# A change to a kernel

A Trainium2 kernel in raw Bass. Each change is traced through the code before it is run; then its result is given, and at the end why.

## The inputs

The reference program's inputs, by name, type and shape:

~~~text
x: float32 [1024, 512]
src: int32 [17408]
dst: int32 [17408]
L0_gnn_W: float32 [512, 512]
L0_gnn_b: float32 [512]
L0_gnn_diffusion_weights: float32 [4]
L0_ffn_Wg: float32 [512, 64]
L0_ffn_bg: float32 [64]
L0_ffn_W1: float32 [64, 512, 256]
L0_ffn_b1: float32 [64, 256]
L0_ffn_W2: float32 [64, 256, 512]
L0_ffn_b2: float32 [64, 512]
L0_ffn_gamma: float32 [512]
L0_ffn_beta: float32 [512]
L1_gnn_W1: float32 [512, 1024]
L1_gnn_att_src1: float32 [8, 128]
L1_gnn_att_dst1: float32 [8, 128]
L1_gnn_b1: float32 [1024]
L1_gnn_W2: float32 [1024, 512]
L1_gnn_att_src2: float32 [8, 64]
L1_gnn_att_dst2: float32 [8, 64]
L1_gnn_b2: float32 [512]
L1_ffn_Wr: float32 [512, 8]
L1_ffn_br: float32 [8]
L1_ffn_W1: float32 [8, 512, 256]
L1_ffn_b1: float32 [8, 256]
L1_ffn_W2: float32 [8, 256, 512]
L1_ffn_b2: float32 [8, 512]
~~~

## The kernel

This version passes the check below. Parts that the changes do not touch are left out, as marked.

~~~python
from contextlib import ExitStack
import concourse.bass as bass
from concourse import mybir
ALU = mybir.AluOpType
ACT = mybir.ActivationFunctionType
F32 = mybir.dt.float32
F32R = mybir.dt.float32r
BF16 = mybir.dt.bfloat16
F16 = mybir.dt.float16
I32 = mybir.dt.int32
U32 = mybir.dt.uint32
X = mybir.AxisListType.X
RMAX = bass.bass_isa.ReduceOp.max
P = 128
KIB = 1024
NEG = -1.0e30
LN_EPS = 1e-5
NEG_SLOPE = 0.2
def build(nc, ins, out):
    x_d, src_d, dst_d = ins["x"], ins["src"], ins["dst"]
    N, D = x_d.shape
    E = src_d.shape[0]
    NT = N // P
    KD = D // P
# ... lines 25 to 29 left out
    HEADS, CH1 = ins["L1_gnn_att_src1"].shape
# ... lines 31 to 35 left out
    EQ = E // EP
    assert E % EP == 0 and EQ <= P and N == 8 * P
    ctx = ExitStack()
    with ctx:
        used = []
        def sem(name):
            used.append(nc.alloc_semaphore(name))
            return used[-1]
# ... lines 44 to 49 left out
        def place(name, shape, dt, at):
            return nc.alloc_sbuf_tensor_at(name, shape, dt, offset=BASE + at)
# ... lines 52 to 54 left out
        PS = ctx.enter_context(nc.psum_tensor("PS", [P, 8, 512], F32))
        x = place("x_res", [P, NT, D], F32, 0)
        xln = place("xln", [P, NT, D], F32, 16 * KIB)
        xT = place("xT", [P, KD, N], F32, 32 * KIB)
# ... lines 59 to 61 left out
        ident = place("ident", [P, P], F32, 98 * KIB)
        onesb = place("onesb", [P, P], BF16, 98 * KIB + 512)
        before = place("before", [P, P], BF16, 98 * KIB + 768)
        zerob = place("zerob", [P, 512], BF16, 99 * KIB)
# ... lines 66 to 83 left out
        def bcast(v, n):
            return v.rearrange("(o n) -> o n", o=1).to_broadcast([P, n])
# ... lines 86 to 91 left out
        def layernorm(name, src, xln, xT, loaded=None):
# ... lines 93 to 99 left out
                    def link(ins):
                        n[0] += 1
                        ins.then_inc(s_chain, 1)
                        dve.wait_ge(s_chain, n[0])
# ... lines 104 to 159 left out
        rows = place("rows", [1, 6, NT], F32, 206 * KIB + 256)
# ... lines 161 to 177 left out
        with nc.Block() as block:
# ... lines 179 to 187 left out
            def _(pool):
                n = [0]
                def link(ins):
                    n[0] += 1
                    ins.then_inc(s_chp, 1)
                    pool.wait_ge(s_chp, n[0])
# ... lines 194 to 208 left out
                for t in range(NT):
                    own = slice(t * P, (t + 1) * P)
# ... lines 211 to 214 left out
            def _(dve):
                n = [0]
                def link(ins):
                    n[0] += 1
                    ins.then_inc(s_chain, 1)
                    dve.wait_ge(s_chain, n[0])
# ... lines 221 to 258 left out
                def scales():
# ... lines 260 to 265 left out
                    dve.scalar_tensor_tensor(nmr[:], mv[:, :, 0], -1.0, rs[:], ALU.mult, ALU.mult).then_inc(s_rs, 1)
# ... lines 267 to 271 left out
                for t in range(NT):
                    first = dve.value_load(rowi[0:1, 0, t:t + 1], min_val=0, max_val=NT * EQ)
# ... lines 274 to 292 left out
                for i in range(NT):
                    own = slice(i * P, (i + 1) * P)
# ... lines 295 to 304 left out
            def _(act):
                def turned_x(t):
                    act.wait_ge(s_xt, t + 1)
                    act.copy(by_tile(xT, t), PS[:, 4, :].rearrange("p (k n) -> p k n", k=KD)).then_inc(s_xtm, 1)
# ... lines 309 to 316 left out
                for t in range(NT):
                    act.activation(xln[:, t, :], x[:, t, :], ACT.Identity, bias=nmr[:, t:t + 1],
                                   scale=rs[:, t:t + 1]).then_inc(s_norm, 1)
                for t in range(NT):
# ... lines 321 to 323 left out
                    act.activation(mask[:, t, :], PS[:, 2 * (t % 2):2 * (t % 2) + 2, :].rearrange("p a n -> p (a n)"),
                                   ACT.Relu, bias=far[:], scale=NEG).then_inc(s_mask, 1)
# ... lines 326 to 332 left out
                    act.copy(hi_x[:, t, :], PS[:, 5, :]).then_inc(s_hi0, 1)
# ... lines 334 to 339 left out
            def _(pe):
# ... lines 341 to 375 left out
                for t in range(NT):
                    first = pe.value_load(rowi[0:1, 0, t:t + 1], min_val=0, max_val=NT * EQ)
# ... lines 378 to 409 left out
        s_sum, s_cur, s_hi, s_lo, s_acc = (sem("gnn_" + k) for k in ("sum", "cur", "hi", "lo", "acc"))
        s_chain = sem("gnn_chain")
        s_one, s_ln, s_none, s_log = (sem("gnn_" + k) for k in ("one", "ln", "none", "log"))
        with nc.Block() as block:
# ... lines 414 to 439 left out
            def _(act):
                for i in range(1, STEPS + 1):
                    for t in range(NT):
# ... lines 443 to 446 left out
                        act.activation(cur[:, n % 2, :], PS[:, n % 2, :], ACT.Copy,
                                       scale=rinv[:, t:t + 1]).then_inc(s_cur, 1)
# ... lines 449 to 453 left out
                        if i < STEPS:
                            act.copy(hi[(i + 1) % 2][:, t, :], cur[:, n % 2, :]).then_inc(s_hi, 1)
            @block.vector
            def _(dve):
                n_link = [0]
                def link(ins):
                    n_link[0] += 1
                    ins.then_inc(s_chain, 1)
                    dve.wait_ge(s_chain, n_link[0])
                def logs(s):
                    dve.wait_ge(s_ln, s + 1)
                    dve.wait_ge(s_none, s + 1)
                    dve.scalar_tensor_tensor(CT[:, s, :], least1[:, s % 2, :], 1 / (1 - NEG_SLOPE), CT[:, s, :],
                                             ALU.mult, ALU.add).then_inc(s_log, 1)
                for i in range(1, STEPS + 1):
                    for t in range(NT):
# ... lines 470 to 472 left out
                        if i == 1:
                            link(dve.tensor_scalar(acc[:, t, :], hi_x[:, t, :].bitcast(F32), wdiff[:, 0:1], None,
                                                   ALU.mult))
                            own = acc[:, t, :].rearrange("p (k n) -> p k n", k=KD)
# ... lines 477 to 484 left out
                        else:
                            dve.wait_ge(s_hi, n + 1)
                            dve.tensor_tensor(lo[(i + 1) % 2][:, t, :], cur[:, n % 2, :],
                                              hi[(i + 1) % 2][:, t, :].bitcast(F32), ALU.subtract).then_inc(s_lo, 1)
# ... lines 489 to 491 left out
        def routing(name, X0, K, logits_w, bias_d, b2_d, flat, NB, xs, xln, xT, sb, prefetch):
            s_w, s_log, s_logm, s_exp, s_pick = (sem(f"{name}_{k}") for k in ("w", "logits", "moved", "exp", "pick"))
            s_rank, s_pos, s_jt, s_sc, s_behind = (sem(f"{name}_{k}") for k in ("rank", "pos", "jtab", "scattered", "behind"))
            s_chain, s_lead, s_gate = sem(name + "_chain"), sem(name + "_lead"), sem(name + "_gate")
            s_sw = sem(name + "_sw")
            s_tw, s_twm, s_ready = sem(name + "_tw"), sem(name + "_twm"), sem(name + "_ready")
# ... lines 498 to 500 left out
            first, more, off, offo, nbi = sb["first"], sb["more"], sb["off"], sb["offo"], sb["nbi"]
            G, MG, pos, posi, offi = sb["G"], sb["MG"], sb["pos"], sb["posi"], sb["offi"]
            jtab, c0, c1, own, owni, start, starti = (
# ... lines 504 to 507 left out
            with nc.Block() as block:
                @block.sync
                def _(sp):
                    sp.dma_start(wg[:], logits_w.rearrange("(k p) n -> p k n", p=P)).then_inc(s_w, 16)
                    sp.dma_start(bg[:], bcast(bias_d, X0)).then_inc(s_w, 16)
                    sp.dma_start(b2s[:], b2_d).then_inc(s_w, 16)
# ... lines 514 to 526 left out
                def _(pe):
                    pe.wait_ge(s_w, 48)
# ... lines 529 to 542 left out
                    pe.matmul(PS[:, 4, 0:X0], onesb[:], zerob[:, 0:X0], start=True, stop=True).then_inc(s_rank, 1)
# ... lines 544 to 548 left out
                def _(act):
# ... lines 550 to 557 left out
                    act.copy(swT[:], PS[0:X0, 6:8, :].rearrange("p a n -> p (a n)")).then_inc(s_twm, 1)
                @block.vector
                def _(dve):
                    n = [0]
                    def link(ins):
                        n[0] += 1
                        ins.then_inc(s_chain, 1)
                        dve.wait_ge(s_chain, n[0])
                    dve.wait_ge(s_w, 48)
                    for t in range(NT):
# ... lines 568 to 574 left out
                        dve.tensor_scalar(nm[:, t:t + 1], nm[:, t:t + 1], -1.0, None, ALU.mult).then_inc(s_ready, 1)
# ... lines 576 to 641 left out
                    rows = cnt if flat else more
# ... lines 643 to 666 left out
        def router_buffers(tag, X0, K, NB, flat, at, scratch=None):
# ... lines 668 to 680 left out
            for group in (names, passing):
                if group is passing:
                    made["end"] = at
                    at = at if scratch is None else scratch
# ... lines 685 to 698 left out
        def load_weights(sp, W1_d, W2_d, one, j, s_w):
            sp.dma_start(w1r[:, j, :, :], W1_d[one].rearrange("o (k p) h -> p (o k) h", p=P)).then_inc(s_w[j], 16)
            sp.dma_start(w2r[:, j, :, :], W2_d[one].rearrange("o (k p) h -> p (o k) h", p=P)).then_inc(s_w[j], 16)
# ... lines 702 to 720 left out
        def wait(eng, s, v):
            if not isinstance(v, int) or v > 0:
                eng.wait_ge(s, v)
# ... lines 724 to 736 left out
        def attention_vectors(pool):
            s_wc, s_att, s_prod = [sem("v_w0"), sem("v_w1")], sem("v_att"), sem("v_prod")
            parts = [(ins[f"L1_gnn_W{n}"], ins[f"L1_gnn_att_src{n}"], ins[f"L1_gnn_att_dst{n}"], v, k, c)
# ... lines 740 to 746 left out
            for i, (W_d, src, dst, v, k, c) in enumerate(parts):
# ... lines 748 to 757 left out
                for a in range(2):
                    pool.tensor_tensor(prod[:], wc[:, i % 2, :], attc[:, a, :], ALU.mult).then_inc(s_prod, 1)
# ... lines 760 to 774 left out
        def experts(tag, blocks, table, W1_d, W2_d, b1_d, xs, ys, rows, loop, s_w, fetched, owner=None,
# ... lines 776 to 778 left out
            s_clear = sem(tag + "_clear")
# ... lines 780 to 789 left out
            s_xg = [sem(f"{tag}_xg{j}") for j in range(4)]
            s_ys = sem(tag + "_ys")
            s_t, s_tm, s_h, s_hm, s_y, s_ym = (sem(tag + "_" + k) for k in ("t", "tm", "h", "hm", "y", "ym"))
            s_hh, s_hl, s_wh, s_wl = (sem(f"{tag}_{k}") for k in ("hh", "hl", "wh", "wl"))
            s_b1, s_b1t, s_b1m = (sem(tag + "_" + k) for k in ("b1", "b1t", "b1m"))
# ... lines 795 to 798 left out
            with nc.Block() as block:
# ... lines 800 to 806 left out
                def _(sp):
                    sp.dma_start(b1s[0:NX, :], b1_d).then_inc(s_b1, 16)
                    def body(e, g, j, last):
                        wait(sp, s_y, e - 3)
# ... lines 811 to 817 left out
                def _(pe):
                    pe.wait_ge(s_b1, 16)
                    for c in range(HC):
                        mm = pe.transpose(PS[:, 6, c * NX:(c + 1) * NX], b1s[0:NX, c * P:(c + 1) * P],
                                          ident[0:NX, 0:NX])
                    mm.then_inc(s_b1t, 1)
                    def turn(e, g, j):
                        pe.wait_ge(s_xg[j], (g + 1) * (16 if counts is None else 32))
                        wait(pe, s_tm, e - 1)
                        for k in range(KD):
                            mm = pe.transpose(PS[:, j % 2, k * P:(k + 1) * P], xg[:, j, k * P:(k + 1) * P], ident[:])
                        mm.then_inc(s_t, 1)
                    def hidden(e, g, j):
                        pe.wait_ge(s_w[j], (g + 1) * 32)
                        pe.wait_ge(s_tm, e + 1)
                        wait(pe, s_hm, e - 1)
# ... lines 834 to 837 left out
                        mm.then_inc(s_h, 1)
                    def output(e, j):
                        pe.wait_ge(s_hl, e + 1)
                        pe.wait_ge(s_wl, e + 1)
                        wait(pe, s_ym, e - 1)
# ... lines 843 to 857 left out
                def _(act):
                    act.wait_ge(s_b1t, 1)
                    act.copy(b1T[:, :, 0:NX], PS[:, 6, 0:HC * NX].rearrange("p (c e) -> p c e", c=HC)).then_inc(s_b1m, 1)
                    act.wait_ge(s_b1m, 1)
                    def body(e, g, j, last):
                        col = expert(act, e)
                        act.wait_ge(s_h, e + 1)
                        wait(act, s_y, e - 1)
# ... lines 866 to 868 left out
                        a.then_inc(s_hm, 1)
                        act.wait_ge(s_hm, e + 1)
                        act.copy(hTh[:, j % 2, :, :], hT[:, j % 2, :, :]).then_inc(s_hh, 1)
# ... lines 872 to 875 left out
                    def upper(e, g, j):
                        act.wait_ge(s_w[j], (g + 1) * 32)
                        wait(act, s_y, e - 1)
                        act.copy(w2h[:, j % 2, :, :], w2r[:, j, :, :]).then_inc(s_wh, 1)
                    def store(e, j):
                        e = e if isinstance(e, int) else within(act.snap(e), 0, blocks - 1)
                        row = first_row(act, table, e, rows)
                        act.wait_ge(s_ym, e + 1)
                        wait(act, s_ys, 16 * (e + 1))
# ... lines 885 to 891 left out
                def _(dve):
                    def turned(e, j):
                        dve.wait_ge(s_t, e + 1)
                        wait(dve, s_h, e - 1)
                        dve.tensor_copy(xgT[:, j % 2, :, :].rearrange("p k n -> p (k n)"), PS[:, j % 2, :]
                                        ).then_inc(s_tm, 1)
                    def moved(e, g, j):
                        dve.wait_ge(s_y, e + 1)
                        wait(dve, s_ys, 16 * (e - 2))
                        dve.tensor_copy(yo[:, j, :], PS[:, 4 + j % 2, :]).then_inc(s_ym, 1)
                    def lower(e, g, j):
                        dve.wait_ge(s_wh, e + 1)
                        dve.tensor_tensor(w2l[:, j % 2, :, :], w2r[:, j, :, :], w2h[:, j % 2, :, :].bitcast(F32),
                                          ALU.subtract).then_inc(s_wl, 1)
                    turned(0, 0)
                    lower(0, 0, 0)
                    def body(e, g, j, last):
                        if not last:
                            turned(e + 1, (j + 1) % 4)
                        if not (isinstance(e, int) and e == 0):
                            moved(e - 1, g if j else g - 1, (j + 3) % 4)
                        dve.wait_ge(s_hh, e + 1)
                        dve.tensor_tensor(hTl[:, j % 2, :, :], hT[:, j % 2, :, :], hTh[:, j % 2, :, :].bitcast(F32),
                                          ALU.subtract).then_inc(s_hl, 1)
# ... lines 916 to 918 left out
                    moved(blocks - 1, (blocks - 1) // 4, (blocks - 1) % 4)
        phase()
        experts("x0", NX0, offi, ins["L0_ffn_W1"], ins["L0_ffn_W2"], ins["L0_ffn_b1"], xs_dram[0], ys_dram[0],
# ... lines 922 to 925 left out
        s_next, s_w, s_xg, s_ys = (sem("x1_" + k) for k in ("next", "w", "xg", "ys"))
        s_t, s_tm, s_h, s_hm, s_y, s_ym = (sem("x1_" + k) for k in ("t", "tm", "h", "hm", "y", "ym"))
        with nc.Block() as block:
            def each(eng, body):
                more = eng.value_load(owni[0:1, NO0:NO0 + 1], min_val=0, max_val=NO0)
                with eng.If(more > 0):
                    with eng.Fori(0, more) as j:
                        eng.wait_ge(s_next, j + 1)
                        body(j)
            @block.sync
            def _(sp):
                def body(j):
# ... lines 938 to 940 left out
                    sp.dma_start(w1r[:, 0, :, :], ins["L0_ffn_W1"][bass.ds(e, 1)].rearrange(
                        "o (k p) h -> p (o k) h", p=P)).then_inc(s_w, 16)
                    sp.dma_start(w2r[:, 0, :, :], ins["L0_ffn_W2"][bass.ds(e, 1)].rearrange(
                        "o (k p) h -> p (o k) h", p=P)).then_inc(s_w, 16)
# ... lines 945 to 951 left out
            def _(pe):
                def body(j):
                    pe.wait_ge(s_xg, (j + 1) * 16)
                    for k in range(KD):
                        mm = pe.transpose(PS[:, 0, k * P:(k + 1) * P], xg[:, 0, k * P:(k + 1) * P], ident[:])
                    mm.then_inc(s_t, 1)
                    pe.wait_ge(s_w, (j + 1) * 32)
# ... lines 959 to 963 left out
                    mm.then_inc(s_h, 1)
                    pe.wait_ge(s_hm, j + 1)
# ... lines 966 to 971 left out
            def _(act):
                def body(j):
                    e = act.value_load(owni[0:1, bass.ds(j, 1)], min_val=0, max_val=NX0 - 1)
                    act.wait_ge(s_h, j + 1)
# ... lines 976 to 978 left out
                    a.then_inc(s_hm, 1)
# ... lines 980 to 994 left out
        s_yb, s_gb = [sem(f"c0_yb{j}") for j in range(4)], sem("c0_gb")
        s_bias, s_sum, s_stat, s_sqrt, s_chain = (sem("c0_" + k) for k in ("bias", "sum", "stat", "sqrt", "chain"))
        s_scale, s_norm, s_beta, s_scaled = (sem("c0_" + k) for k in ("scale", "norm", "beta", "scaled"))
        with nc.Block() as block:
            @block.sync
            def _(sp):
                sp.dma_start(gamma[:], bcast(ins["L0_ffn_gamma"], D)).then_inc(s_gb, 16)
                sp.dma_start(beta[:], bcast(ins["L0_ffn_beta"], D)).then_inc(s_gb, 16)
# ... lines 1003 to 1021 left out
            def _(act):
# ... lines 1023 to 1025 left out
                for t in range(NT):
                    act.activation(o0[:, t, :], o0[:, t, :], ACT.Identity, bias=shift[:, t:t + 1],
                                   scale=rs[:, t:t + 1]).then_inc(s_norm, 1)
            @block.vector
            def _(dve):
                n = [0]
                def link(ins):
                    n[0] += 1
                    ins.then_inc(s_chain, 1)
                    dve.wait_ge(s_chain, n[0])
                top = r0["top"]
                for t in range(NT):
# ... lines 1038 to 1040 left out
                    link(dve.scalar_tensor_tensor(o0[:, t, :], yb[:, t % 4, 0, :], top[:, t, 0:1], o0[:, t, :],
                                                  ALU.mult, ALU.add))
                    dve.scalar_tensor_tensor(o0[:, t, :], yb[:, t % 4, 1, :], top[:, t, 1:2], o0[:, t, :],
                                             ALU.mult, ALU.add).then_inc(s_sum, 1)
# ... lines 1045 to 1051 left out
                link(dve.tensor_tensor(tq[:], tq[:], ve[:], ALU.mult))
                link(dve.tensor_tensor(tq[:], tq[:], sq[:], ALU.add))
                link(dve.tensor_scalar(tq[:], tq[:], 0.5, None, ALU.mult))
                link(dve.reciprocal(rs[:], tq[:]))
                dve.scalar_tensor_tensor(shift[:], mv[:, :, 0], -1.0, rs[:], ALU.mult, ALU.mult).then_inc(s_scale, 1)
                dve.wait_ge(s_gb, 32)
                dve.wait_ge(s_beta, NT)
                for t in range(NT + 1):
                    if t < NT:
                        dve.wait_ge(s_norm, t + 1)
                        dve.tensor_tensor(o0[:, t, :], o0[:, t, :], gamma[:], ALU.mult).then_inc(s_scaled, 1)
                    if t:
                        dve.wait_ge(s_scaled, t)
                        last = dve.tensor_tensor(x[:, t - 1, :], x[:, t - 1, :], o0[:, t - 1, :], ALU.add)
                link(last)
        x2T = place("x2T", [P, KF, N], F32, 16 * KIB)
        ab = place("ab", [P, NT, 2 * HEADS], F32, 96 * KIB + 768)
        as02 = place("as02", [P, NT, HEADS], F32, 97 * KIB + 256)
        b1T2 = place("b1T2", [P, HEADS], F32, 97 * KIB + 512)
        dn = place("dn", [P, 12], F32, 97 * KIB + 544)
        rd = place("rd", [P, 12], F32, 97 * KIB + 608)
# ... lines 1073 to 1082 stand in the diff
        adb = place("adb", [P, 2, N], F32, 185 * KIB)
        qb = place("qb", [P, 2, N], F32, 193 * KIB)
        o1 = place("o1", [P, 9, CH1], F32, 201 * KIB)
        def wide(first_bank):
            return PS[:, first_bank:first_bank + 2, :].rearrange("p a n -> p (a n)")
        def attend(tag, KI, CH, xT, W, W_d, v, h, bias_d, adr, qdr, final):
            F = HEADS * CH
            FH = F // 2
            PER = min(512 // (CH + 1), 4)
# ... lines 1092 to 1109 stand in the diff
            s_bias, s_relu, s_sum, s_all, s_exp, s_O, s_ev, s_tr, s_xm, s_chain = (
                sem(f"{tag}_{k}") for k in ("bias", "relu", "sum", "scores", "exp", "O", "ev", "tr", "xm", "chain"))
            s_oT, s_z, s_ze, s_ln = (sem(f"{tag}_{k}") for k in ("oT", "z", "ze", "ln"))
            with nc.Block() as block:
                @block.sync
                def _(sp):
                    for half in range(2):
                        sp.dma_start(W[half][:], W_d.rearrange(
                            "(k p) n -> p k n", p=P)[:, :, half * FH:(half + 1) * FH]).then_inc(s_w[half], 16)
                    if not final:
                        with nc.allow_non_contiguous_dma(reason="one value per head and partition"):
                            sp.dma_start(b1T2[:], bias_d.rearrange("(h c) -> c h", c=CH)).then_inc(s_bias, 16)
                    sp.wait_ge(s_am, 1)
                    sp.dma_start(adr, aTs[:]).then_inc(s_row, 16)
                    sp.wait_ge(s_row, 16)
# ... lines 1125 to 1157 stand in the diff
                    def exp(k):
                        hd, s = k // NT, k % NT
                        act.wait_ge(s_all, k + 1)
                        wait(act, s_O, k - PR + 1)
                        act.activation(PT[:, k % PR, :], am[:, k % RING, :], ACT.Exp, bias=as02[:, s, hd:hd + 1],
                                       scale=1 - NEG_SLOPE).then_inc(s_exp, 1)
                    def moved(hd):
                        act.wait_ge(s_O, NT * hd + NT)
                        wait(act, s_tr, hd)
                        act.copy(oT[:], PS[0:CH + 1, 0:2, :].rearrange("p a n -> p (a n)")).then_inc(s_oT, 1)
                    def out(hd, half):
# ... lines 1169 to 1194 stand in the diff
                        if not final and s == 1 and hd >= 2:
                            out(hd - 2, 1)
                    if not final:
                        out(HEADS - 2, 1)
                        out(HEADS - 1, 0)
                        out(HEADS - 1, 1)
                    else:
                        moved(HEADS - 1)
# ... lines 1203 to 1205 left out
                                           accum_out=sq[:, t:t + 1]).then_inc(s_ze, 1)
                            act.wait_ge(s_ze, t + 1)
                        act.activation(ve[:], sq[:], ACT.Ln).then_inc(s_ln, 1)
                @block.vector
                def _(dve):
                    def link(ins, n, s=s_chain):
                        ins.then_inc(s, 1)
                        dve.wait_ge(s, n)
# ... lines 1214 to 1231 stand in the diff
                        dve.tensor_tensor(am[:, k % RING, :], RELU, am[:, k % RING, :], ALU.add).then_inc(s_all, 1)
                    def normed(hd):
                        if final:
                            dve.wait_ge(s_tr, hd + 1)
                        else:
                            dve.wait_ge(s_O, NT * hd + NT)
                        bank = 2 if final else 0
                        O = PS[:, bank:bank + NBK, 0:PER * (CH + 1)].rearrange("p b (t c) -> p b t c", c=CH + 1)
                        link(dve.tensor_scalar(dn[:, 0:NBK * PER].rearrange("p (b t) -> p b t", t=PER), O[:, :, :, CH],
                                               1e-16, None, ALU.add), 2 * hd + 1)
                        link(dve.reciprocal(rd[:, 0:NBK * PER], dn[:, 0:NBK * PER]), 2 * hd + 2)
                        scale = rd[:, 0:NBK * PER].rearrange("p (b t) -> p b t", t=PER).unsqueeze(3).to_broadcast(
                            [P, NBK, PER, CH])
                        if final:
                            dst = zo[:, :, hd * CH:(hd + 1) * CH]
# ... lines 1247 to 1276 stand in the diff
                            n += 2
                            link(dve.tensor_tensor(zo[:, t, :], zo[:, t, :], bias[:], ALU.add), n - 1)
                            link(dve.tensor_reduce(dn[:, 0:1], zo[:, t, :], X, ALU.max), n)
                            dve.tensor_scalar(nmt[:, t:t + 1], dn[:, 0:1], -1.0, None, ALU.mult).then_inc(s_z, 1)
                            dve.wait_ge(s_z, t + 1)
                        dve.wait_ge(s_ln, 1)
                        link(dve.tensor_tensor(ve[:], ve[:], nmt[:], ALU.subtract), n + 1)
                        for t in range(NT):
                            last = dve.scalar_tensor_tensor(x[:, t, :], zo[:, t, :], ve[:, t:t + 1], x[:, t, :],
                                                            ALU.subtract, ALU.add)
                        link(last, n + 2)
                @block.tensor
                def _(pe):
                    for half in range(2):
                        for k in range(KI):
                            mm = pe.matmul(PS[0:2 * HEADS, 4 + half, :], v[:, k, :], xT[:, k, half * 512:(half + 1) * 512],
                                           start=(k == 0), stop=(k == KI - 1))
                    mm.then_inc(s_a, 1)
                    pe.wait_ge(s_am, 1)
                    for t in range(NT):
                        mm = pe.transpose(PS[:, 3, t * 2 * HEADS:(t + 1) * 2 * HEADS], aTs[:, t * P:(t + 1) * P],
                                          ident[0:2 * HEADS, 0:2 * HEADS])
# ... lines 1299 to 1328 stand in the diff
                                           PT[:, (NT * hd + s) % PR, half * 512:(half + 1) * 512], start=(s == 0),
                                           stop=(s == NT - 1))
                        mm.then_inc(s_O, 1)
# ... lines 1332 to 1384 stand in the diff
        W1t = [place(f"W1t{j}", [P, KD, F1 // 2], F32, at * KIB) for j, at in ((0, 16), (1, 177))]
        phase()
        attend("a1", KD, CH1, xT, W1t, ins["L1_gnn_W1"], v1, h1, ins["L1_gnn_b1"], a_dram[0], q_dram[0], False)
        h2 = place("h2", [P, NT, HEADS, CH2 + 1], F32, 112 * KIB)
        W2t = [place(f"W2t{j}", [P, KF, HEADS * CH2 // 2], F32, at * KIB) for j, at in ((0, 129), (1, 177))]
        phase()
        attend("a2", KF, CH2, x2T, W2t, ins["L1_gnn_W2"], v2, h2, ins["L1_gnn_b2"], a_dram[1], q_dram[1], True)
# ... lines 1392 to 1398 left out
        routing("rt1", NX1, 1, ins["L1_ffn_Wr"], ins["L1_ffn_br"], ins["L1_ffn_b2"], True, NB1,
                xs_dram[1], xln3, xT3, r1, lambda sp: None)
        def straight(eng, body):
# ... lines 1402 to 1404 left out
        experts("x2", NB1, r1["starti"], ins["L1_ffn_W1"], ins["L1_ffn_W2"], ins["L1_ffn_b1"], xs_dram[1],
# ... lines 1406 to 1408 left out
        s_zb, s_bias, s_sum, s_add, s_out = [sem(f"f_zb{t}") for t in range(NT)], sem("f_bias"), sem("f_sum"), sem("f_add"), sem("f_out")
        with nc.Block() as block:
# ... lines 1411 to 1427 left out
            def _(dve):
                for t in range(NT):
# ... lines 1430 to 1433 left out
                    dve.scalar_tensor_tensor(x[:, t, :], zb[:, t, :], r1["gate"][:, t:t + 1], x[:, t, :],
                                             ALU.mult, ALU.add).then_inc(s_add, 1)
_NAMES = ["x", "src", "dst", "L0_gnn_W", "L0_gnn_b", "L0_gnn_diffusion_weights", "L0_ffn_Wg", "L0_ffn_bg",
# ... lines 1437 to 1453 left out
~~~

## The check

Each version is built for the chip and then run in the instruction-level simulator with its race detector on. The run must end, and the outputs must be finite and agree with the reference within bounds. A version can fail by a data race, a semaphore race, a deadlock, NaN or inf, wrong values, a read of memory that it has not written, or a refusal by the build. The simulator fills memory that was never written with NaN and refuses most reads of bytes that still belong to an earlier tile.

## Change 1, to the kernel above

~~~diff
--- before.py
+++ after.py
@@ -1073,10 +1073,14 @@
         spare = place("spare", [P, HEADS], F32, 97 * KIB + 672)
         mrow = place("mrow", [P, 2, NT], F32, 97 * KIB + 704)
         zx = place("zx", [P, NT], F32, 97 * KIB + 768)
+        zy = place("zy", [P, NT], F32, 97 * KIB + 864)
         q4 = place("q4", [P, 2, NT], F32, 97 * KIB + 800)
         RING = 4
         PR = 4
         aTs = place("aTs", [2 * HEADS, N], F32, 102 * KIB)
+        a3 = place("a3", [P, N], BF16, 110 * KIB)
+        sel = place("sel", [P, 2 * HEADS], BF16, 97 * KIB + 896)
+        A3 = 64 + 2 * HEADS
         masked = place("masked", [P, N], F32, 106 * KIB)
         am = place("am", [P, RING, N], F32, 145 * KIB)
         PT = place("PT", [P, PR, N], F32, 161 * KIB)
@@ -1092,18 +1096,43 @@
             NBK = -(-NT // PER)
             SLOPE = 1 / NEG_SLOPE
             PAIRS = HEADS * NT
+            EVS = 1 if final else NBK
             RELU, ASB = wide(4), wide(6)
-            H_AFTER = {(0, 1): 0, (0, 3): 1, (0, 5): 2, (1, 1): 3, (1, 5): 4, (2, 1): 5, (2, 5): 6, (3, 1): 7}
-            H_MOVED = {(0, 4): 0, (0, 6): 1, (1, 0): 2, (1, 4): 3, (2, 0): 4, (2, 4): 5, (3, 0): 6, (3, 4): 7}
-            MAXED = {2: (0,), 3: (1,), 4: (2,), 5: (3,), 6: (4,), 7: (5, 6)}
+            H0 = 6
+            H_AFTER = dict(zip(((0, 1), (0, 3), (1, 1), (1, 5), (2, 1), (2, 5), (3, 5), (4, 1), (4, 5), (5, 1)),
+                               range(H0, 2 * NT)))
+            H_MOVED = {(hd + (s + 3) // NT, (s + 3) % NT): i for (hd, s), i in H_AFTER.items()}
+            def h_units(hd, s):
+                if hd < HEADS // 2:
+                    return s + 1
+                return NT + (hd - HEADS // 2) // 2 * (NT // 2) + s // 2 + 1
+            EARLY = 5
+            FIRST = {0: ((1, 5),), 1: ((1, 6),), 2: ((1, 7),), 3: ((2, 0), (2, 1)), 4: ((2, 2), (2, 3)),
+                     5: ((2, 4), (2, 5)), 6: ((2, 6), (2, 7)), 7: ((3, 0),)}
+            LATER = ({0: (1,), 1: (2,), 2: (3,), 3: (4,), 5: (5, 6), 6: (7,)} if final else
+                     {1: (1,), 2: (2,), 3: (3,), 4: (4, 5), 5: (6,), 6: (7,)})
+            def maxima(hd, s):
+                if hd == 0:
+                    return FIRST[s]
+                if s == NT - 1:
+                    return ((hd + 3, 0),) if hd + 3 < HEADS else ()
+                return tuple((hd + 2, t) for t in LATER.get(s, ())) if hd + 2 < HEADS else ()
+            A_ROW = {1: 2, **{8 * (hd - 3) + 5: hd for hd in range(3, HEADS)}}
+            Q_AFTER = {4: 1, 7: 2, **{NT * (hd - 1): hd for hd in range(3, HEADS)}}
             def h_before(hd, s):
-                return sum(at < (hd, s) for at in H_AFTER)
+                return H0 + sum(at < (hd, s) for at in H_AFTER)
             if final:
                 bias = place(tag + "_bias", [P, F], F32, 16 * KIB)
                 zo = place(tag + "_zo", [P, NT, F], F32, 129 * KIB)
                 zt = place(tag + "_zt", [P, 2, F], F32, 18 * KIB)
                 oT = place(tag + "_oT", [CH + 1, N], F32, 201 * KIB)
-            s_in, s_w = [sem(f"{tag}_rows{j}") for j in range(2)], [sem(f"{tag}_w{j}") for j in range(2)]
+            s_ad, s_qb = [sem(f"{tag}_ad{j}") for j in range(2)], [sem(f"{tag}_qb{j}") for j in range(2)]
+            s_w = [sem(f"{tag}_w{j}") for j in range(2)]
+            s_q0, s_q0m = sem(tag + "_q0"), sem(tag + "_q0_moved")
+            s_sel, s_high, s_rest, s_mid, s_last, s_a3 = (
+                sem(f"{tag}_{k}") for k in ("sel", "a_high", "a_rest", "a_mid", "a_last", "a_parts"))
+            rest = place(tag + "_rest", [2 * HEADS, N], F32, 157 * KIB)
+            mid = place(tag + "_mid", [2 * HEADS, N], BF16, 173 * KIB)
             s_a, s_am, s_row, s_b, s_bm, s_h, s_hm, s_ones, s_as, s_max, s_q, s_qc, s_qrow = (
                 sem(f"{tag}_{k}") for k in ("a", "am", "row", "b", "bm", "h", "hm", "ones", "as", "max", "q", "qc",
                                             "qrow"))
@@ -1125,33 +1154,62 @@
                     for hd in range(HEADS):
                         if hd >= 2:
                             sp.wait_ge(s_exp, NT * (hd - 1))
-                        sp.dma_start(adb[:, hd % 2, :], bcast(adr[HEADS + hd], N)).then_inc(s_in[hd % 2], 16)
-                        sp.wait_ge(s_q, hd + 1)
-                        with nc.allow_non_contiguous_dma(reason="one value per tile and partition"):
-                            sp.dma_start(qdr[hd].rearrange("(t p) -> p t", p=P), q4[:, hd % 2, :]).then_inc(s_qrow, 16)
-                        sp.wait_ge(s_qrow, 16 * (hd + 1))
-                        sp.dma_start(qb[:, hd % 2, :], bcast(qdr[hd], N)).then_inc(s_in[hd % 2], 16)
-                        if final and hd == 4:
+                        sp.dma_start(adb[:, hd % 2, :], bcast(adr[HEADS + hd], N)).then_inc(s_ad[hd % 2], 16)
+                        if hd:
+                            sp.wait_ge(s_q, hd + 1)
+                            with nc.allow_non_contiguous_dma(reason="one value per tile and partition"):
+                                sp.dma_start(qdr[hd].rearrange("(t p) -> p t", p=P), q4[:, hd % 2, :]
+                                             ).then_inc(s_qrow, 16)
+                            sp.wait_ge(s_qrow, 16 * hd)
+                            sp.dma_start(qb[:, hd % 2, :], bcast(qdr[hd], N)).then_inc(s_qb[hd % 2], 16)
+                        if final and hd == HEADS - 1:
                             sp.wait_ge(s_hm, 2 * NT)
                             sp.dma_start(bias[:], bcast(bias_d, F)).then_inc(s_bias, 16)
-                def rows_in(eng, hd):
-                    eng.wait_ge(s_in[hd % 2], (hd // 2 + 1) * 32)
                 @block.gpsimd
                 def _(pool):
+                    def link(ins, n, s=s_qc):
+                        ins.then_inc(s, 1)
+                        pool.wait_ge(s, n)
+                    def q(hd):
+                        pool.wait_ge(s_max, NT * hd + NT)
+                        a_dst = ab[:, :, HEADS + hd:HEADS + hd + 1].rearrange("p t o -> p (t o)")
+                        link(pool.tensor_tensor(zx[:], mrow[:, hd % 2, :], a_dst, ALU.add), 4 * hd + 1)
+                        link(pool.tensor_scalar(zy[:], zx[:], 0.0, SLOPE - 1, ALU.max, ALU.mult), 4 * hd + 2)
+                        link(pool.tensor_tensor(zx[:], zx[:], zy[:], ALU.add), 4 * hd + 3)
+                        link(pool.tensor_tensor(zx[:], a_dst, zx[:], ALU.subtract), 4 * hd + 4)
+                        wait(pool, s_qrow, 16 * (hd - 2))
+                        pool.tensor_scalar(q4[:, hd % 2, :], zx[:], 1 / (SLOPE - 1), None, ALU.mult).then_inc(s_q, 1)
                     pool.memset(h[:, :, :, CH:CH + 1], 1.0).then_inc(s_ones, 1)
+                    pool.memset(a3[:], 0.0)
+                    pool.memset(sel[:], 0.0).then_inc(s_sel, 1)
+                    pool.wait_ge(s_sel, 1)
+                    for at in (0, 32, 64):
+                        own = slice(at, at + 2 * HEADS)
+                        pool.tensor_copy(sel[own, :], ident[own, own])
+                    pool.wait_ge(s_high, 1)
+                    pool.tensor_tensor(rest[:], aTs[:], a3[0:2 * HEADS, :], ALU.subtract).then_inc(s_rest, 1)
+                    pool.wait_ge(s_mid, 1)
+                    pool.tensor_tensor(rest[:], rest[:], mid[:], ALU.subtract).then_inc(s_last, 1)
+                    pool.wait_ge(s_bm, 1)
+                    q(0)
+                    pool.wait_ge(s_a3, 1)
                     for k in range(PAIRS):
                         hd, s = k // NT, k % NT
-                        if s == 0:
-                            rows_in(pool, hd)
+                        if k == 0:
+                            pool.wait_ge(s_q0m, 1)
+                        elif s == 0:
+                            pool.wait_ge(s_qb[hd % 2], 16 * (hd // 2 + hd % 2))
                         wait(pool, s_exp, k - RING + 1)
                         pool.tensor_tensor(am[:, k % RING, :], CT[:, s, :], qb[:, hd % 2, :], ALU.add
                                            ).then_inc(s_sum, 1)
+                        if k in Q_AFTER:
+                            q(Q_AFTER[k])
                 @block.scalar
                 def _(act):
                     def relu(k):
                         hd, s = k // NT, k % NT
                         if s == 0:
-                            rows_in(act, hd)
+                            act.wait_ge(s_ad[hd % 2], 16 * (hd // 2 + 1))
                         wait(act, s_all, k)
                         act.activation(RELU, adb[:, hd % 2, :], ACT.Relu, bias=ab[:, s, hd:hd + 1]
                                        ).then_inc(s_relu, 1)
@@ -1169,26 +1227,47 @@
                         act.wait_ge(s_tr, 2 * hd + half + 1)
                         act.activation(x2T[:, hd, half * 512:(half + 1) * 512], PS[:, 3, :], ACT.Relu,
                                        bias=b1T2[:, hd:hd + 1]).then_inc(s_xm, 1)
-                    def h_moved(half, t, bank):
-                        act.wait_ge(s_h, half * NT + t + 1)
-                        act.copy(h[:, t, half * HEADS // 2:(half + 1) * HEADS // 2, 0:CH],
-                                 PS[:, bank, 0:FH].rearrange("p (h c) -> p h c", c=CH)).then_inc(s_hm, 1)
+                    def h_moved(i, bank):
+                        act.wait_ge(s_h, i + 1)
+                        if i < NT:
+                            act.copy(h[:, i, 0:HEADS // 2, 0:CH],
+                                     PS[:, bank, 0:FH].rearrange("p (h c) -> p h c", c=CH)).then_inc(s_hm, 1)
+                            return
+                        quarter, t = (i - NT) // (NT // 2), (i - NT) % (NT // 2) * 2
+                        first = HEADS // 2 + 2 * quarter
+                        act.copy(h[:, t:t + 2, first:first + 2, 0:CH],
+                                 PS[:, bank, 0:FH].rearrange("p (t h c) -> p t h c", h=2, c=CH)).then_inc(s_hm, 1)
                     act.wait_ge(s_a, 1)
                     act.copy(aTs[:], PS[0:2 * HEADS, 4:6, :].rearrange("p a n -> p (a n)")).then_inc(s_am, 1)
-                    for t in range(NT):
-                        h_moved(0, t, t % 2)
+                    act.wait_ge(s_am, 1)
+                    act.wait_ge(s_sel, 1)
+                    act.copy(a3[0:2 * HEADS, :], aTs[:]).then_inc(s_high, 1)
+                    h_moved(0, 0)
+                    act.wait_ge(s_rest, 1)
+                    act.copy(mid[:], rest[:]).then_inc(s_mid, 1)
+                    h_moved(1, 1)
+                    act.wait_ge(s_mid, 1)
+                    act.copy(a3[32:32 + 2 * HEADS, :], mid[:])
+                    act.wait_ge(s_last, 1)
+                    act.copy(a3[64:64 + 2 * HEADS, :], rest[:]).then_inc(s_a3, 1)
+                    for i in range(2, H0 - 2):
+                        h_moved(i, i % 2)
+                    act.wait_ge(s_q0, 1)
+                    act.copy(qb[:, 0, :], PS[:, 2:4, :].rearrange("p a n -> p (a n)")).then_inc(s_q0m, 1)
                     if not final:
                         act.wait_ge(s_bias, 16)
                     act.wait_ge(s_bm, 2)
                     relu(0)
+                    for i in range(H0 - 2, H0):
+                        h_moved(i, i % 2)
                     for k in range(PAIRS):
                         hd, s = k // NT, k % NT
                         if k + 1 < PAIRS:
                             relu(k + 1)
                         exp(k)
                         if (hd, s) in H_MOVED:
-                            h_moved(1, H_MOVED[hd, s], 3)
-                        if final and s == 1 and hd:
+                            h_moved(H_MOVED[hd, s], 3)
+                        if final and s == 0 and hd:
                             moved(hd - 1)
                         if not final and s == 6 and hd:
                             out(hd - 1, 0)
@@ -1214,18 +1293,11 @@
                     def maxed(hd, t):
                         if t == 0:
                             dve.wait_ge(s_as, hd + 1)
+                            wait(dve, s_q, hd - 1)
                         wait(dve, s_max, NT * hd + t)
                         dve.memset(spare[:, t:t + 1], 0.0)
                         dve.tensor_tensor_reduce(masked[:], ASB, mask[:, t, :], 1.0, -3.0e38, ALU.subtract, ALU.max,
                                                  mrow[:, hd % 2, t:t + 1]).then_inc(s_max, 1)
-                    def q(hd):
-                        dve.wait_ge(s_max, NT * hd + NT)
-                        a_dst = ab[:, :, HEADS + hd:HEADS + hd + 1].rearrange("p t o -> p (t o)")
-                        link(dve.tensor_tensor(zx[:], mrow[:, hd % 2, :], a_dst, ALU.add), 3 * hd + 1, s_qc)
-                        link(dve.scalar_tensor_tensor(zx[:], zx[:], SLOPE, zx[:], ALU.mult, ALU.max), 3 * hd + 2, s_qc)
-                        link(dve.tensor_tensor(zx[:], a_dst, zx[:], ALU.subtract), 3 * hd + 3, s_qc)
-                        wait(dve, s_qrow, 16 * (hd - 1))
-                        dve.tensor_scalar(q4[:, hd % 2, :], zx[:], 1 / (SLOPE - 1), None, ALU.mult).then_inc(s_q, 1)
                     def counted(k):
                         dve.wait_ge(s_sum, k + 1)
                         dve.wait_ge(s_relu, k + 1)
@@ -1247,30 +1319,31 @@
                         else:
                             wait(dve, s_tr, 2 * hd)
                             dst = o1[:, 0:NBK * PER, :]
-                        dve.tensor_tensor(dst.rearrange("p (b t) c -> p b t c", t=PER), O[:, :, :, 0:CH], scale,
-                                          ALU.mult).then_inc(s_ev, 1)
+                        dst = dst.rearrange("p (b t) c -> p b t c", t=PER)
+                        if final:
+                            dve.tensor_tensor(dst, O[:, :, :, 0:CH], scale, ALU.mult).then_inc(s_ev, 1)
+                        else:
+                            for b in range(NBK):
+                                dve.tensor_tensor(dst[:, b, :, :], O[:, b, :, 0:CH], scale[:, b, :, :], ALU.mult
+                                                  ).then_inc(s_ev, 1)
                     dve.wait_ge(s_b, 1)
                     dve.tensor_copy(ab[:].rearrange("p t h -> p (t h)"), PS[:, 3, 0:NT * 2 * HEADS]).then_inc(s_bm, 1)
                     dve.wait_ge(s_bm, 1)
                     dve.tensor_scalar(as02[:], ab[:, :, 0:HEADS], NEG_SLOPE, None, ALU.mult).then_inc(s_bm, 1)
-                    for hd in range(2):
-                        for t in range(NT):
-                            maxed(hd, t)
-                        q(hd)
+                    for t in range(NT):
+                        maxed(0, t)
+                    for t in range(EARLY):
+                        maxed(1, t)
                     for k in range(PAIRS):
                         hd, s = k // NT, k % NT
                         counted(k)
-                        if s == 0 and hd and hd + 1 < HEADS:
-                            maxed(hd + 1, NT - 1)
-                            q(hd + 1)
-                        if hd and s == (4 if final else 1):
+                        if hd and s == (4 if final else 0):
                             normed(hd - 1)
-                        if hd + 2 < HEADS:
-                            for t in MAXED.get(s, ()):
-                                maxed(hd + 2, t)
+                        for ahead, t in maxima(hd, s):
+                            maxed(ahead, t)
                     normed(HEADS - 1)
                     if final:
-                        dve.wait_ge(s_ev, HEADS)
+                        dve.wait_ge(s_ev, HEADS * EVS)
                         dve.wait_ge(s_bias, 16)
                         n = 2 * HEADS
                         for t in range(NT):
@@ -1299,30 +1372,45 @@
                     mm.then_inc(s_b, 1)
                     def a_row(hd):
                         wait(pe, s_max, NT * hd)
+                        if hd >= 2:
+                            pe.wait_ge(s_a3, 1)
+                            for half in range(2):
+                                mm = pe.matmul(PS[:, 6 + half, :], sel[0:A3, hd:hd + 1].to_broadcast([A3, P]),
+                                               a3[0:A3, half * 512:(half + 1) * 512], start=True, stop=True)
+                            mm.then_inc(s_as, 1)
+                            return
                         for half in range(2):
                             mm = pe.matmul(PS[:, 6 + half, :], ident[0:2 * HEADS, hd:hd + 1].to_broadcast([2 * HEADS, P]),
                                            aTs[:, half * 512:(half + 1) * 512], start=True, stop=True)
                         mm.then_inc(s_as, 1)
-                    def h_tile(half, t, bank):
-                        for k in range(KI):
-                            mm = pe.matmul(PS[:, bank, 0:FH], xT[:, k, t * P:(t + 1) * P],
-                                           W[half][:, k, :], start=(k == 0), stop=(k == KI - 1))
+                    def h_tile(i, bank):
+                        FQ = FH // 2
+                        quarter, t = (i - NT) // (NT // 2), (i - NT) % (NT // 2) * 2
+                        parts = ([(i, 0, slice(0, FH), slice(0, FH))] if i < NT else
+                                 [(t + n, 1, slice(quarter * FQ, (quarter + 1) * FQ), slice(n * FQ, (n + 1) * FQ))
+                                  for n in range(2)])
+                        for tile, half, columns_in, columns_out in parts:
+                            for k in range(KI):
+                                mm = pe.matmul(PS[:, bank, columns_out], xT[:, k, tile * P:(tile + 1) * P],
+                                               W[half][:, k, columns_in], start=(k == 0), stop=(k == KI - 1))
                         mm.then_inc(s_h, 1)
+                    def h_ready(hd, s):
+                        pe.wait_ge(s_hm, h_units(hd, s))
                     def gather(hd, s):
-                        if s == 0:
-                            wait(pe, s_ev, hd)
-                            for b in range(NBK):
-                                pe.matmul(PS[:, b, 0:PER * (CH + 1)], onesb[:], zerob[:, 0:PER * (CH + 1)],
-                                          start=True, stop=False)
+                        h_ready(hd, s)
                         pe.wait_ge(s_exp, NT * hd + s + 1)
                         for d in range(NT):
+                            if s == 0 and d % PER == 0:
+                                wait(pe, s_ev, NBK * (hd - 1) + d // PER + 1)
                             mm = pe.matmul(PS[:, d // PER, (d % PER) * (CH + 1):(d % PER + 1) * (CH + 1)],
-                                           PT[:, (NT * hd + s) % PR, d * P:(d + 1) * P], h[:, s, hd, :], start=False,
+                                           PT[:, (NT * hd + s) % PR, d * P:(d + 1) * P], h[:, s, hd, :],
+                                           start=(s == 0 and d % PER == 0),
                                            stop=(s == NT - 1 and d in (NT - 1, *range(PER - 1, NT, PER))))
                         mm.then_inc(s_O, 1)
                     def columns(hd, s):
                         if s == 0:
                             wait(pe, s_oT, hd)
+                        h_ready(hd, s)
                         pe.wait_ge(s_exp, NT * hd + s + 1)
                         for half in range(2):
                             mm = pe.matmul(PS[0:CH + 1, half, :], h[:, s, hd, :],
@@ -1332,53 +1420,60 @@
                     def rows(hd, moved):
                         pe.wait_ge(s_oT, hd + 1)
                         wait(pe, s_ev, hd)
-                        wait(pe, s_hm, NT + moved)
+                        wait(pe, s_hm, moved)
                         for d in range(NT):
                             mm = pe.transpose(PS[:, 2 + d // PER, (d % PER) * (CH + 1):(d % PER + 1) * (CH + 1)],
                                               oT[:, d * P:(d + 1) * P], ident[0:CH + 1, 0:CH + 1])
                         mm.then_inc(s_tr, 1)
                     def turned(hd, half, moved):
-                        pe.wait_ge(s_ev, hd + 1)
+                        pe.wait_ge(s_ev, EVS * (hd + 1))
                         wait(pe, s_xm, 2 * hd + half)
-                        pe.wait_ge(s_hm, NT + moved)
+                        pe.wait_ge(s_hm, moved)
                         for d in range(NT // 2):
                             mm = pe.transpose(PS[:, 3, d * P:(d + 1) * P], o1[:, half * NT // 2 + d, :], ident[:])
                         mm.then_inc(s_tr, 1)
+                    def q_row(hd):
+                        pe.wait_ge(s_q, hd + 1)
+                        pe.wait_ge(s_bm, 1)
+                        for t in range(NT):
+                            mm = pe.matmul(PS[:, 2 + t // 4, (t % 4) * P:(t % 4 + 1) * P],
+                                           q4[:, hd % 2, t:t + 1].to_broadcast([P, P]), ident[:], start=True, stop=True)
+                        mm.then_inc(s_q0, 1)
                     a_row(0)
                     pe.wait_ge(s_w[0], 16)
-                    for t in range(NT):
-                        wait(pe, s_hm, t - 1)
-                        h_tile(0, t, t % 2)
-                        if t == 4:
+                    for i in range(H0):
+                        wait(pe, s_hm, i - 1)
+                        h_tile(i, i % 2)
+                        if i == H0 - 3:
                             a_row(1)
+                            q_row(0)
                     pe.wait_ge(s_w[1], 16)
-                    pe.wait_ge(s_hm, NT)
+                    pe.wait_ge(s_hm, H0)
+                    pe.wait_ge(s_q0m, 1)
                     pe.wait_ge(s_ones, 1)
-                    pe.wait_ge(s_bm, 1)
                     turns = 0
                     for k in range(PAIRS):
                         hd, s = k // NT, k % NT
-                        if s == 0 and hd + 2 < HEADS:
-                            a_row(hd + 2)
+                        if k in A_ROW:
+                            a_row(A_ROW[k])
                         columns(hd, s) if final else gather(hd, s)
                         if (hd, s) in H_AFTER:
-                            t = H_AFTER[hd, s]
-                            wait(pe, s_hm, NT + t)
+                            wait(pe, s_hm, H_AFTER[hd, s])
                             if final:
                                 wait(pe, s_ev, hd if s > 2 else hd - 1)
                             else:
                                 wait(pe, s_xm, turns)
-                            h_tile(1, t, 3)
+                            h_tile(H_AFTER[hd, s], 3)
                         if final and s == 2 and hd:
                             rows(hd - 1, h_before(hd, s))
                         if not final and s in (3, 7) and hd:
                             turned(hd - 1, s // 7, h_before(hd, s))
                             turns += 1
                     if final:
-                        rows(HEADS - 1, NT)
+                        rows(HEADS - 1, 2 * NT)
                     else:
-                        turned(HEADS - 1, 0, NT)
-                        turned(HEADS - 1, 1, NT)
+                        turned(HEADS - 1, 0, 2 * NT)
+                        turned(HEADS - 1, 1, 2 * NT)
         phase()
         layernorm("ln2", x, xln, xT)
         h1 = place("h1", [P, NT, HEADS, CH1 + 1], F32, 112 * KIB)
~~~

### Trace

1. The hunks, in order.
 - Buffers: adds `zy` (97K+864), `a3` (110K), `sel` (97K+896), `A3`.
 - Tables: new `H_AFTER`, `H_MOVED`, `FIRST`, `LATER`, `A_ROW`, `Q_AFTER`. New semaphores, and `rest` (157K), `mid` (173K).
 - SP: separate `s_ad`/`s_qb`; head 0 skips its q DMA; the final bias moves to the last head.
 - Pool: `q`, the `sel` build, the residual subtractions.
 - ACT: bf16 splits into `a3`, `qb[:,0]` copied from banks 2:4, new `h_moved` units.
 - DVE: loses `q`, spreads `maxed`, splits the `s_ev` increments per bank.
 - PE: bf16 `a_row`, units of `h_tile`, `gather` without the zero matmul, `q_row`.

2. Space. `q4` ends at 97K+864, `zy` at +896, and `sel` at +928 if `HEADS`=8, below `ident` at 98K. `masked` covers 106–110K and `a3` 110–112K, and h starts at 112K. Any older owners of 110K stand in left-out lines. `rest` (157–161K) shares bytes with `am` slot 3; `mid` (173–175K) shares with `PT` slot 3. Does either get overwritten early? Pool waits `s_a3` before any `am` write. That increment sits on the ACT copy that last reads `rest`. `exp(3)` waits `s_all` 4, which DVE increments only behind its wait for `relu(3)`, and `relu(3)` follows the copies on ACT's queue, which the Trainium skill's TensorE page calls strict FIFO, so its increment covers them; Pool's read of `mid` is behind `s_last`. Both closed.

3. Split of a. Pool clears `a3` and `sel`, with `s_sel` on the second memset. ACT waits for it and for `s_am`, then writes `a3[0:16]` (`s_high`). Pool forms `rest` (`s_rest`), ACT `mid` (`s_mid`), Pool the last residue (`s_last`). ACT writes rows 32:48 and 64:80 (`s_a3`). The `a3` memset has no increment of its own; each core takes its own share of Pool instructions in order, and the increment after it covers the same partitions. The `sel` copies precede the `s_rest` increment on Pool, so `s_a3` covers them for PE. Starts 0, 32 and 64 suit the engines. The gaps 16:32 and 48:64 are zero in both operands, so `A3`=80 sums three bf16 parts, about 24 bits. Both matmul operands are bf16. Values hold.

4. q on Pool. z + max(z,0)·(SLOPE−1) gives 5z for positive z and z otherwise, equal to the old max. Links are 4·hd+1..4, matching four increments per head. Reads of `mrow` wait `s_max` 8·hd+8, and DVE rewrites a slot only after `wait(dve, s_q, hd - 1)`: head 2 needs 1, head 3 needs 2. `q4` slot 0 for q(2), after k=7, follows `s_q0m`, hence PE's read. q(3) needs `s_qrow` 16, the DMA of head 1. No operand lies in PSUM.

5. SP counts. `s_qb[1]` gets 16 at head 1 and 32 at head 3; the wait gives 16·(0+1) and 16·(1+1). `s_qb[0]` gets its first 16 at head 2; the wait gives 16·(1+0). The last head, 7, needs 64, the fourth DMA. SP waits `s_exp` 8·(hd−1) before refilling. Each full count belongs to one finished DMA.

6. Startup. PE at i=3 runs `a_row(1)` (`s_max` 8) and `q_row(0)` (`s_q` 1). Pool's q(0) needs `s_mid`, which needs ACT past `h_moved(0)`, already issued. ACT moves units 2 and 3, waits `s_q0`, copies banks 2:4, runs `relu(0)`, then moves units 4 and 5. PE's i=4 and 5 need `s_hm` 3 and 4, reached earlier. Bank 3 is free of `ab` by `pe.wait_ge(s_bm, 1)`. Does the loop reuse banks 0–3 too soon? `s_hm` 6 and `s_q0m` precede it.

7. Early loop. DVE enters with `s_max`=13; counted(0..2) add (1,5),(1,6),(1,7) for 16. PE's `a_row(2)` at k=1 needs 16, and DVE needs only relu(2) and sum(2), both available with `s_O`=1. Pool's q(1) after k=4 needs the same 16. Head 2's maxima end at k=6 with 24; `a_row(3)` at k=5 and q(2) after k=7 wait for that. ACT's exp(4) and exp(5) need `s_O` 1 and 2, present. PE's unit 7 at k=3 needs `s_hm` 7, from `h_moved(6)` at ACT k=4, whose exp needs `s_O` 1. No cycle.

8. Middle, first call. `a_row(4)` at k=13 waits 32, reached at DVE k=14; relu(14) is issued before exp(13). `turned(0,0)` at k=11 needs `h_before(1,3)`=9, moved at ACT k=12 with `s_O` 9 present. `turned(0,1)` at k=15 needs 10, moved at ACT k=16, whose exp needs 13. DVE increments `s_all` to 17 before `normed(1)` waits `s_tr` 2. Closed. The last unit, 15, is issued at (5,1) and moved at (5,4). `maxed(7,7)` comes at (5,6), and q(7) follows pool k=48. All reachable.

9. Reuse of `x2T`. Unit 7 reads `W[0]` at 16K at (0,3), before `turned(0,0)` that `out(0,0)` awaits. Unit 15 reads `xT` at (5,1), before `turned(4,0)` at (5,3). PE's program order plus `s_tr` closes both.

10. Units. With `CH1`=128, unit 8 writes tiles 0 and 1, columns 0:256 then 256:512, and the copy reads (t h c). The second start clears bits, not finished data, per the Trainium skill's PSUM page. `h_units(4,s)` is 9+s//2, and heads 6 and 7 need 13+s//2. Correct.

11. Removed zero matmul. `PER`=3 and `NBK`=3, so `normed` reads a ninth slot in bank 2, columns 258:387, that no gather writes. Is it unwritten? `q_row` wrote t=0..3 across bank 2, all 512 columns, under this call, and the PSUM page says a start leaves those bytes. The reciprocal feeds only `o1[8]`, which `turned` never reads. The starts at d=0, 3 and 6 clear bits, so the others overwrite at s=0. The waits `3·(hd−1)+b+1` match the increments per bank.

12. Second call, taking `CH2`=64. `NBK`=2, `EVS`=1. `rows(0)` at k=10 needs 9, moved at ACT k=12; DVE's `normed(0)` comes after counted(12). Unit 9 at (1,5) needs `s_ev` 1. `zo` over `W2t0` is written after `rows(0)`, past unit 7. `bias` over `x2T` waits `s_hm` 16. All ordered.

13. Forecast. The riskiest access is the ninth slot in bank 2; the full-bank `q_row` write, ordered before it, gives finite bytes that are then discarded. The dense wait web closed at every trip traced. The remaining doubt is unseen placements and the unincremented `a3` memset. A pass is expected.

Verdict before the run: it passes the check (chance of passing: 77 in 100).

### Result

The version passed the check. It also gave the right result on a Trainium2 chip.

## Why change 1 passed

A near version failed with a data race:

~~~text
RaceCondition: Single-core race (core 0)
WRITE(q4_6466) without proper synchronization with prior op READ(sel_6469) which is PE instruction #2261, but this WRITE is only synchronized with PE instructions through #2251.
Prior Instruction I-7845 :  PE Matmult out=[dt.float32@PS_set+3584:[[4096, 128], [1, 512]]] in=[dt.bfloat16@a3_6468_set+512:[[1024, 80], [1, 512]], dt.bfloat16@sel_6469_set+2:[[16, 80], [0, 128]]] start_tensor_calc=True stop_tensor_calc=True tile_size=(128, 128) tile_position=(0, 0)  update:S[a1_as]++1
[cut]
~~~

From that version to this one:

~~~diff
--- before.py
+++ after.py
@@ -1080,5 +1080,5 @@
         aTs = place("aTs", [2 * HEADS, N], F32, 102 * KIB)
         a3 = place("a3", [P, N], BF16, 110 * KIB)
-        sel = place("sel", [P, 2 * HEADS], BF16, 97 * KIB + 832)
+        sel = place("sel", [P, 2 * HEADS], BF16, 97 * KIB + 896)
         A3 = 64 + 2 * HEADS
         masked = place("masked", [P, N], F32, 106 * KIB)
@@ -1163,5 +1163,5 @@
                             sp.wait_ge(s_qrow, 16 * hd)
                             sp.dma_start(qb[:, hd % 2, :], bcast(qdr[hd], N)).then_inc(s_qb[hd % 2], 16)
-                        if final and hd == 4:
+                        if final and hd == HEADS - 1:
                             sp.wait_ge(s_hm, 2 * NT)
                             sp.dma_start(bias[:], bcast(bias_d, F)).then_inc(s_bias, 16)
~~~

The easiest place to break was the small scratch area near 97 KiB. With `NT` = 8, `q4` is 2·8·4 = 64 bytes per partition from +800, so it ends at +864. `zy` fills +864 to +896. `sel`, now at `97 * KIB + 896`, takes 32 bytes and ends at +928, below `ident` at 98 KiB.

In the near version `sel` stood at +832, exactly on `q4` slot 1. The message pairs a write of `q4` with the PE read of `sel` at element 2, half 1, which is `a_row(2)`. The write is likely `q(1)` on Pool: it and `a_row(2)` both need `s_max` 16, and nothing orders them against each other. The rule comes from the code and the message: tensors placed by hand on shared bytes need a wait or other proper synchronization between users on different engines of which one writes.

The other line also matters. With `hd == 4`, SP would wait for `s_hm` 16 before it loads head 5's `adb`, while unit 15 is issued only at (5,1) and moved at (5,4). That would likely deadlock the final call (not run). At `HEADS - 1` every row load is already issued before that wait.

The trace in hindsight. The forecast was right. Step 2 decided the near version's case: it put the end of `q4` at +864, the end of `zy` at +896 and `sel` below `ident`. Recounted, 800+64, 864+32 and 896+32 agree. Steps 6 to 8 closed the waits on trips that recount correctly, and step 11's ninth slot is filled by `q_row`. Step 12 assumed `CH2` = 64, which is not printed, and said of the bias load only that it "waits `s_hm` 16", without testing that wait for a cycle; it closes because it sits at the last head. The pass settles the doubts over unseen placements and the `a3` memset as far as the check goes, and the separate chip run gave the right result.

To carry over. When a change places a new buffer at a fixed offset, add up the bytes of every neighbour, including the second slot of a double-buffered one. When a DMA queue gains or moves a wait, check that it does not hold back a load which the awaited work needs.
